# A change to a kernel

A Trainium2 kernel in raw Bass. Each change is traced through the code before it is run; then its result is given, and at the end why.

## The inputs

The reference program's inputs, by name, type and shape:

~~~text
x: float32 [1250, 1024]
src: int32 [20000]
dst: int32 [20000]
edge_type_8: int32 [20000]
L0_gnn_weight: float32 [8, 1024, 1024]
L0_gnn_root: float32 [1024, 1024]
L0_gnn_bias: float32 [1024]
L0_gnn_w_gate: float32 [2048, 1024]
L0_gnn_b_gate: float32 [1024]
L1_gnn_W: float32 [1024, 1024]
L1_gnn_b: float32 [1024]
~~~

## The kernel

This version passes the check below. Parts that the changes do not touch are left out, as marked.

~~~python
import concourse.bass as bass
from concourse import mybir
from contextlib import ExitStack
F32 = mybir.dt.float32
F32R = mybir.dt.float32r
F16 = mybir.dt.float16
BF16 = mybir.dt.bfloat16
I32 = mybir.dt.int32
U16 = mybir.dt.uint16
ALU = mybir.AluOpType
ACT = mybir.ActivationFunctionType
AXIS_X = mybir.AxisListType.X
P = 128
N, D, R, E = 1250, 1024, 8, 20000
NT = (N + P - 1) // P
NPAD = NT * P
LAST = N - (NT - 1) * P
KT = D // P
HW = 512
# ... lines 20 to 70 left out
        self.eng, self.sem, self.at = eng, sem, 0
    def link(self, ins):
        ins.then_inc(self.sem, 1)
        self.at = self.at + 1
        self.eng.wait_ge(self.sem, self.at)
def gnn_resnorm_kernel(nc, x, src, dst, edge_type, w_rel, w_root, b_root, w_gate, b_gate, w_gcn, b_gcn, out):
# ... lines 77 to 79 left out
    agg_d = dram("agg", (NPAD, HW))
# ... lines 81 to 87 left out
    with ctx:
# ... lines 89 to 110 left out
        WORK = place("WORK", [P, 7 * D], F32, "work")
# ... lines 112 to 115 left out
        xhi = XHI[:, :].rearrange("p (k n) -> p k n", k=KT)
        xlo = XLO[:, :].rearrange("p (k n) -> p k n", k=KT)
        rows_hi, rows_lo = (place(name, [P, KT * NPAD], F32, at_name)[:, :].rearrange("p (k n) -> p k n", k=KT)
                            for name, at_name in (("ROWS_HI", "xt_hi"), ("ROWS_LO", "xt_lo")))
        GCN = 2 * KT * HW
        gcn_hi = XHI[:, 0:GCN].rearrange("p (k n) -> p k n", k=KT)
        gcn_lo = XLO[:, D:D + GCN].rearrange("p (k n) -> p k n", k=KT)
        UT = GCN
        ut_hi, ut_lo = XHI[:, UT:UT + D], XLO[:, UT + D:UT + 2 * D]
        sp0_hi, sp0_lo = SPHI[:, 0:D], SPLO[:, 0:D]
        BIAS_GATE = place("BIAS_GATE", [P, D], F32, "xt_lo")
        GATE_UPPER = place("GATE_UPPER", [P, 2, D], F32, "w_hi")
        BIAS_GCN = place("BIAS_GCN", [P, D], F32, "xt_hi", 4 * NPAD * 4)
        wraw = place("WRAW", [P, 2 * KT * HW], F32, "w_lo")[:, :].rearrange("p (b k n) -> p b k n", b=2, k=KT)
        gcn_raw = place("GCNRAW", [P, GCN], F32, "xt_lo", D * 4)[:, :].rearrange("p (k n) -> p k n", k=KT)
        whi = WHI[:, :].rearrange("p (b k n) -> p b k n", b=2, k=KT)
        wlo = WLO[:, :].rearrange("p (b k n) -> p b k n", b=2, k=KT)
        hhi = WHI[:, :].rearrange("p (s n) -> p s n", s=KT)
        hlo = WLO[:, :].rearrange("p (s n) -> p s n", s=KT)
        sp_hi = SPHI[:, :].rearrange("p (r n) -> p r n", r=SLOTS)
        sp_lo = SPLO[:, :].rearrange("p (r n) -> p r n", r=SLOTS)
        HST_HI = place("HST_HI", [P, D], F32R, "stage")
        HST_LO = place("HST_LO", [P, D], F32R, "xt_hi", (UT + D) * 4)
        CIN = [place("CIN0", [P, NPAD], U16, "raw_w"), place("CIN1", [P, NPAD], U16, "stage")]
        U = WORK[:, 0:NT * HW].rearrange("p (g n) -> p g n", g=NT)
        COUNT = WORK[:, 0:NT * NPAD // 2].bitcast(U16)
        RAW2 = place("RAW2", [P, 2, HW], F32, "raw_w")
# ... lines 143 to 149 stand in the diff
        TANH_MAIN = place("TANH", [P, D], F32, "early")[:, :]
        TANH_SECOND = WORK[:, 5 * D:6 * D]
        GATE = [place("GATE", [P, D], F32, "split_hi", 4 * D)[:, :], WORK[:, 0:D]]
        TANH_ODD = WORK[:, D:2 * D]
        X1 = [place("X1", [P, D], F32, "split_lo", 4 * D)[:, :], WORK[:, 5 * D:6 * D]]
        HLAST = place("HLAST", [P, 2, D], F32R, "work")
        res = [WORK[:, (2 + b) * D:(3 + b) * D] for b in range(2)]
        result = [WORK[:, (5 + b) * D:(6 + b) * D] for b in range(2)]
        KEYHOT = place("KEYHOT", [P, 2, CHUNK, NKEY], F16, "split_hi")
        GRPHOT = place("GRPHOT", [P, 2, CHUNK, NT], F16, "split_hi", 2 * CHUNK * NKEY * 2)
        LOCHOT = place("LOCHOT", [P, 2, CHUNK, P], F16, "split_lo")
        LANEHOT = place("LANEHOT", [P, CHUNK, P], F16, "split_lo")
        SAME = place("SAME", [P, CHUNK, EPART], F16, "split_lo", 4 * KB)
        DSTHOT = place("DSTHOT", [P, HOTS, NCOL], BF16, "split_hi")
        SRCHOT = place("SRCHOT", [P, HOTS, P], BF16, "raw_w", KB)
        TALLY = place("TALLY", [P, 2, NCOL], I32, "split_hi", HOTS * NCOL * 2)
        WORTH = place("WORTH", [P, ETILES], F32, "raw_w")
        FIELDS = place("FIELDS", [P, 5, ETILES], I32, "split_lo")
        PADREC = place("PADREC", [P, ETILES, 4], I32, "split_hi")
        BEFORE = [place(f"BEFORE{b}", [P, CHUNKS, CHUNK, NT], F32, "work", b * 4 * ECOL * NT) for b in range(2)]
        EDGE_IN = place("EDGE_IN", [EROWS, 3, 2 * EPART], I32, "work", 4 * ECOL * NT)
        EDGE_F = place("EDGE_F", [EROWS, 3, 2 * EPART], F32, "work", 4 * ECOL * NT + 3 * KB)
        EDGE_LOC = place("EDGE_LOC", [EROWS, 2 * EPART], I32, "work")
        EDGE_16 = place("EDGE_16", [EROWS, 2, 2 * EPART], F16, "work", KB)
        KEY_PART = place("KEY_PART", [EPART, CHUNK, NKEY], F32, "work", 4 * ECOL * NT)
        GRP_PART = place("GRP_PART", [EPART, CHUNK, 2, NT], F32, "work", 4 * ECOL * NT + 4 * CHUNK * NKEY)
        fields_at = 8 * ECOL * NT
# ... lines 177 to 242 left out
        def sem(name):
            return ctx.enter_context(nc.semaphore(name))
# ... lines 245 to 281 left out
        src_fields = sem("src_fields")
        src_hot_ready = sem("src_hot_ready")
        cells_done = sem("cells_done")
        deg_max_ready = sem("deg_max_ready")
        deg_max_turned = sem("deg_max_turned")
        large_ready = sem("large_ready")
        cells_taken = sem("cells_taken")
        cells_added = sem("cells_added")
        count_out = sem("count_out")
        work_clear = sem("work_clear")
        rows_free = sem("rows_free")
        got = [sem(f"got{b}") for b in range(RAWS)]
        row_scaled = sem("row_scaled")
        row_added = sem("row_added")
        msg_hi = sem("msg_hi")
        msg_split = sem("msg_split")
        tri_ready = sem("tri_ready")
        tri_done = sem("tri_done")
        tri_added = sem("tri_added")
        agg_out = sem("agg_out")
        u0_in = [sem(f"u0_in{b}") for b in range(4)]
        u0_summed = sem("u0_summed")
        u0_turned = sem("u0_turned")
        u0_hi = sem("u0_hi")
        u0_split = sem("u0_split")
        upper_done = sem("upper_done")
        upper_taken = sem("upper_taken")
        bias_in = sem("bias_in")
# ... lines 310 to 315 stand in the diff
        gcn_high_done = sem("gcn_high_done")
        gcn_split = [sem(f"gcn_split{h}") for h in range(2)]
        mixed = sem("mixed")
        u_ready = sem("u_ready")
        u_turned = sem("u_turned")
        u_hi = sem("u_hi")
        u_split = sem("u_split")
        tanh_done = sem("tanh_done")
        z_done = sem("z_done")
        z_read = sem("z_read")
        x1_ready = sem("x1_ready")
        x1_turned = sem("x1_turned")
        x1_hi = sem("x1_hi")
        x1_split = sem("x1_split")
        x1_out = [sem(f"x1_out{b}") for b in range(2)]
        var_ready = sem("var_ready")
        rstd_ready = sem("rstd_ready")
        h_done = sem("h_done")
        h_hi = sem("h_hi")
        h_split = sem("h_split")
        h_out = sem("h_out")
        h_in = [sem(f"h_in{s}") for s in range(KT)]
        c_in = [sem(f"c_in{b}") for b in range(2)]
        c_high = sem("c_high")
        c_split = sem("c_split")
        conv_done = sem("conv_done")
        conv_read = sem("conv_read")
        res_in = [sem(f"res_in{b}") for b in range(2)]
# ... lines 344 to 348 left out
        dve_chain = sem("dve_chain")
        pool_chain = sem("pool_chain")
        block = ctx.enter_context(nc.Block())
        def tanh_of(t):
            if t == 1:
                return TANH_SECOND
            return TANH_ODD if t % 2 else TANH_MAIN
# ... lines 356 to 364 left out
        def gate_upper_of(t):
            if t == 1:
                return rows_hi.rearrange("p k n -> p (k n)")[:, 0:2 * D].rearrange("p (h n) -> p h n", h=2)[:, :, HW:D]
            return (X1[0] if t == 0 else GATE_UPPER[:, t % 2, :]).rearrange("p (h n) -> p h n", h=2)
# ... lines 369 to 388 left out
        def _(sp):
# ... lines 390 to 399 left out
                if t >= 2:
                    sp.wait_ge(x_turned, 2 * (t - 1))
                rows = min(P, N - t * P)
                sp.dma_start(XIN[0:rows, t % 2, :], x[t * P:t * P + rows, :]).then_inc(x_in[t % 2], 16)
            load_x(0)
            load_x(1)
            for k in range(KT):
                load_slice(0, k, w_rel[0], 0)
            for i, a in enumerate((src, dst, edge_type)):
                sp.dma_start(EDGE_IN[:, i, :], a.rearrange("(r q) -> r q", r=EROWS)).then_inc(edges_in, 16)
            load_x(2)
            load_x(3)
            for k in range(KT):
                load_slice(1, k, w_rel[1], 0)
                if 1 <= k < NT - 3:
                    load_x(3 + k)
            for h in range(2):
                for i in range(1 - h, R // 2):
                    for b in range(2):
                        weight = w_rel[bass.ds(2 * i + b, 1), :, :].rearrange("a p n -> (a p) n")
                        load_unit(2 * i + (b + h * R), b, weight, h)
            for n, (weight, h) in enumerate([(w_root, 0), (w_root, 1), (w_gate[D:2 * D], 0), (w_gate[D:2 * D], 1)]):
                load_unit(UNITS_Y + n, n % 2, weight, h)
            def load_gate_slice(b, s):
                k, h = b * (KT // 2) + s % (KT // 2), s // (KT // 2)
                sp.dma_start(wraw[:, b, s, :], w_gate[k * P:(k + 1) * P, h * HW:(h + 1) * HW]).then_inc(w_in[b][s], 16)
            root_d, gate_d, upper_d = (y_d[u * NPAD:(u + 2) * NPAD, :].rearrange("(h n) c -> n h c", h=2)
# ... lines 427 to 435 stand in the diff
                    sp.wait_ge(tri_done, 2 * NTRI)
                if t == 1:
                    sp.wait_ge(u_ready, 2)
                    sp.wait_ge(u0_turned, NT)
                if t == 2:
                    sp.wait_ge(upper_done, 2 * NT)
                for b in range(2):
                    sp.wait_ge(y_out[b], 16 * ((UNITS_Y + 4) * NT // 2 + t + 1))
                after(sp, mixed, t - 1)
                for rows, part in ((GATE[t % 2].rearrange("p (h n) -> p h n", h=2), gate_d), (gate_upper_of(t), upper_d)):
                    sp.dma_start(rows, part[bass.ds(t * P, P), :, :]).then_inc(gate_in[t % 2], 16)
            def load_rows(t):
                after(sp, mixed, t)
                rows = min(P, N - t * P)
                sp.dma_start(XROWS[0:rows, :], x[t * P:t * P + rows, :]).then_inc(rows_in, 16)
            def load_u0(t):
                after(sp, u0_summed, t - 3)
                for part, rows in ((rows_hi, agg_d[t * P:(t + 1) * P, :]),
                                   (rows_lo, y_d[(UNITS_Y * NT + t) * P:(UNITS_Y * NT + t + 1) * P, :])):
                    sp.dma_start(row_slot(part, t), rows.rearrange("p (k n) -> p k n", k=2)).then_inc(u0_in[t % 4], 16)
            for b in range(2):
                sp.wait_ge(y_out[b], 16 * (UNITS_Y + 2) * NT // 2)
            sp.wait_ge(agg_out, 16)
            for t in range(NT):
                landed((UNITS_Y + 3) * NT + max(0, t - 1) - 1)
                if t < KT:
                    load_gate_slice(0, t)
                if t > 4:
                    load_u0(t - 5)
            for t in range(NT // 2):
                sp.wait_ge(gemm_done, (UNITS_Y + 4) * NT)
                load_u0(t + NT // 2)
                load_gate_slice(1, t)
            for t in range(NT // 2, KT):
                sp.wait_ge(upper_done, 2 * (t - 2))
                load_gate_slice(1, t)
# ... lines 472 to 484 stand in the diff
                if t + 1 < NT:
                    load_gate(t + 1)
                load_rows(t)
                if t + 3 < NT:
                    load_u(t + 3)
            def load_c(d, b):
                after(sp, c_split, d - 1)
                sp.dma_start(CIN[b][:, :], count_d[:, bass.ds(d * NPAD, NPAD)]).then_inc(c_in[b], 16)
            def load_res(d, b):
                after(sp, out_ready, d - 1)
                sp.dma_start(res[b], x1_d[bass.ds(d * P, P), :]).then_inc(res_in[b], 16)
            sp.wait_ge(tanh_done, NT)
            load_c(0, 0)
            sp.wait_ge(z_done, NT)
            sp.wait_ge(z_read, NT)
            for s in range(KT):
                sp.wait_ge(h_out, 32 * (s + 1))
                sp.dma_start(hhi[:, s, :].bitcast(F32), hhi_d[s * P:(s + 1) * P, :]).then_inc(h_in[s], 16)
                sp.dma_start(hlo[:, s, :].bitcast(F32), hlo_d[s * P:(s + 1) * P, :]).then_inc(h_in[s], 16)
            load_c(1, 1)
            for b in range(2):
                sp.wait_ge(x1_out[b], 16 * NT // 2)
            sp.wait_ge(h_done, NT)
            sp.dma_start(BIAS_GCN[:, :], b_gcn.partition_broadcast(P)).then_inc(bias1_in, 16)
            for b in range(2):
                load_res(b, b)
            for i in range(1, NT // 2):
# ... lines 512 to 515 left out
        def _(pool):
# ... lines 517 to 545 left out
            def scatter_half(i, b, peeled):
                if not peeled:
                    pool.wait_ge(scattered[b], i * (16 * RING))
                col = bass.ds(i * (2 * RING) + b * RING, RING)
# ... lines 550 to 553 left out
                for j in range(RING):
                    pool.indirect_dma_start(
                        out=rec_d, out_offset=bass.IndirectOffsetOnAxis(ap=IDX[0:EPART, b, j:j + 1], axis=0),
# ... lines 557 to 583 left out
            def bias_into_sums(run):
                pool.dma_start(U[:, 0, :], b_root[run * HW:(run + 1) * HW].partition_broadcast(P)).then_inc(bias_in, 16)
# ... lines 586 to 593 left out
            for run in range(2):
# ... lines 595 to 597 left out
                for tile in range(ETILES):
# ... lines 599 to 601 left out
                    pool.indirect_dma_start(
                        out=raw[slot], out_offset=None, in_=y_d[0:(run + 1) * YROWS, :],
                        in_offset=bass.IndirectOffsetOnAxis(ap=REC[:, tile, 0:1], axis=0),
                        bounds_check=(run + 1) * YROWS - 1, oob_is_err=False).then_inc(got[slot], 16)
                if run == 0:
                    pool.wait_ge(tri_added, NTRI)
                    pool.dma_start(agg_d[0:NPAD, :].rearrange("(g p) n -> p g n", p=P), U).then_inc(agg_out, 16)
# ... lines 609 to 630 left out
        def _(pe):
# ... lines 632 to 784 left out
            def turn_u(t):
                pe.wait_ge(u_ready, t + 1)
                after(pe, u_split, t)
                for k in range(KT // 2):
                    last = pe.transpose(PM[:, 0, k * P:(k + 1) * P], USUM[:, HW + k * P:HW + (k + 1) * P], IDENT[:, :])
                last.then_inc(u_turned, 1)
            def gate(t, h):
# ... lines 792 to 798 left out
                after(pe, z_read, t if t > 2 else t - 1)
# ... lines 800 to 809 left out
            def turn_x1(t):
                pe.wait_ge(x1_ready, t + 1)
                after(pe, x1_split, t)
                for k in range(KT):
                    last = pe.transpose(PM[:, 2 + k // 4, (k % 4) * P:(k % 4 + 1) * P], X1[t % 2][:, k * P:(k + 1) * P], IDENT[:, :])
                last.then_inc(x1_turned, 1)
            def conv_in(t, h):
                if h == 0:
                    pe.wait_ge(x1_split, t + 1)
                    if t == 0:
                        pe.wait_ge(z_read, 2)
                    elif t == NT - 2:
                        pe.wait_ge(z_read, NT)
# ... lines 823 to 837 left out
            gate(0, 0)
            gate(0, 1)
            turn_u(2)
            gate(1, 0)
            gate(1, 1)
            gate(2, 0)
            turn_x1(0)
            gate(2, 1)
# ... lines 846 to 848 left out
            gate(3, 0)
            for i in range(1, NT - 3):
                turn_x1(i)
                gate(i + 2, 1)
# ... lines 853 to 855 left out
                gate(i + 3, 0)
            turn_x1(NT - 3)
            gate(NT - 1, 1)
# ... lines 859 to 919 left out
        def _(act):
# ... lines 921 to 935 left out
            def store_y(i, jt):
# ... lines 937 to 939 left out
                act.dma_start(y_d[bass.ds(q * P, P), :], STAGE[:, b, :]).then_inc(y_out[b], 16)
# ... lines 941 to 998 left out
                for s in range(start, end):
                    if s % 2 == 0:
                        tile_end(s)
                    if s > STEPS_GEMM:
                        take_upper(s - STEPS_GEMM - 1)
                        store_upper(s - STEPS_GEMM - 1)
                    for tri in tris.get(s, ()):
                        if run is None:
                            take_counts(tri)
                        else:
                            message(tri, run)
            x_high(0)
            for k in range(KT):
                if k == 2:
                    x_high(1)
                act.wait_ge(w_in[0][k], 16)
                w_high(k, whi[:, 0, :, :], wraw[:, 0, :, :])
            for jt in range(TILES_BODY - 1):
                evac(0, jt)
                store_y(0, jt)
                if jt + 2 < NT:
                    x_high(jt + 2)
                w_high_next(0, jt)
            steps(SUBSTEPS, RUN0_FROM - LEAD, COUNT_TRIS)
            act.wait_ge(sorted_in, 16)
            steps(RUN0_FROM - LEAD, RUN1_FROM - LEAD, ahead(RUN0_TRIS), 0)
            steps(RUN1_FROM - LEAD, TURN0_STEP, ahead(RUN1_TRIS), 1)
            def gcn_high(h, ks):
                cols = slice(h * HW, (h + 1) * HW)
                for k in ks:
                    if h == 1 and k == 0:
                        act.wait_ge(z_read, 1)
                    act.wait_ge(gcn_in[2 * h + k // (KT // 2)], 16)
                    nc.scalar.activation(gcn_hi[:, k, cols], gcn_raw_of(h, slice(k, k + 1))[:, 0, :], ACT.Copy).then_inc(gcn_high_done, 1)
            def u_high(t):
                act.wait_ge(u_turned, t + 1)
                if t > 1:
                    act.wait_ge(z_done, t if t > 2 else t - 1)
                nc.scalar.activation(u_parts(t)[0], PM[:, 0, :], ACT.Copy).then_inc(u_hi, 1)
            def tanh_u(t):
                act.wait_ge(u_ready, t + 1)
                if t not in (1, 3):
                    after(act, mixed, t - 1)
                nc.scalar.activation(tanh_of(t), USUM, ACT.Tanh).then_inc(tanh_done, 1)
            def h_high(t, d0, d1):
                act.wait_ge(h_done, t + 1)
                act.wait_ge(dinv_src_ready, 2)
                for half, d_ap in ((0, d0), (1, d1)):
                    nc.scalar.activation(d_ap, PG[:, h_bank(t) + half, :], ACT.Copy, scale=DINV_SRC[:, bass.ds(t, 1)]).then_inc(h_hi, 1)
            def x1_high(t):
                act.wait_ge(x1_turned, t + 1)
                if t == 0:
                    act.wait_ge(z_done, 2)
                elif t == NT - 2:
                    act.wait_ge(z_done, NT)
                else:
                    act.wait_ge(h_done, t if t < NT - 2 else t - 1)
                for half in range(2):
                    nc.scalar.activation(x1_parts(t)[0][:, half * HW:(half + 1) * HW], PM[:, 2 + half, :], ACT.Copy).then_inc(x1_hi, 1)
                act.dma_start(x1_d[bass.ds(t * P, P), :], X1[t % 2]).then_inc(x1_out[t % 2], 16)
            def h_store(t):
                act.wait_ge(h_split, t + 1)
                act.dma_start(hhi_d[bass.ds(t * P, P), :], HST_HI[:, :].bitcast(F32)).then_inc(h_out, 16)
                act.dma_start(hlo_d[bass.ds(t * P, P), :], HST_LO[:, :].bitcast(F32)).then_inc(h_out, 16)
            def staged_h(t):
                if t == 0:
                    for b in range(2):
                        act.wait_ge(y_out[b], 16 * (UNITS_Y + 6) * NT // 2)
                after(act, h_out, t * 32)
                h_high(t, HST_HI[:, 0:HW], HST_HI[:, HW:D])
            u_high(0)
            tanh_u(0)
            steps(TURN0_STEP, STEPS_ALL - 1)
            gcn_high(0, range(EARLY))
            steps(STEPS_ALL - 1, STEPS_ALL)
            u_high(1)
            tanh_u(1)
            gcn_high(0, range(EARLY, KT))
            steps(STEPS_ALL, STEPS_ALL + 1)
            u_high(2)
            gcn_high(1, range(KT // 2, KT))
            tanh_u(2)
            gcn_high(1, range(KT // 2))
            x1_high(0)
            for i in range(NT - 3):
                if i > 0:
                    x1_high(i)
                    h_store(i - 1)
                u_high(i + 3)
                tanh_u(i + 3)
                staged_h(i)
            x1_high(NT - 3)
            h_store(NT - 4)
            x1_high(NT - 2)
            staged_h(NT - 3)
            h_store(NT - 3)
            x1_high(NT - 1)
            h_high(NT - 2, HLAST[:, 0, 0:HW], HLAST[:, 0, HW:D])
            def counts_high(d, b):
                act.wait_ge(c_in[b], (d - b) * 8 + 16)
                act.wait_ge(h_done, NT if d > 0 else NT - 1)
                if d == 0:
                    act.wait_ge(x1_out[0], 16 * NT // 2)
                after(act, conv_done, d - 1)
                nc.scalar.activation(counts_of(d, b)[0].rearrange("p (s n) -> p s n", s=NT),
                                     CIN[b][:, :].rearrange("p (n s) -> p s n", s=NT), ACT.Copy).then_inc(c_high, 1)
            counts_high(0, 0)
            h_high(NT - 1, ut_hi[:, 0:HW], ut_hi[:, HW:D])
            counts_high(1, 1)
            act.wait_ge(h_out, 32 * KT)
            for b in range(2):
                act.wait_ge(x1_out[b], 16 * NT // 2)
            def store(d, b, rows):
                act.wait_ge(out_ready, d + 1)
                if rows == P:
                    act.dma_start(out[bass.ds(d * P, P), :], result[b]).then_inc(out_done[b], 16)
# ... lines 1115 to 1125 left out
        def _(dve):
# ... lines 1127 to 1159 left out
            def edge_fields():
# ... lines 1161 to 1168 left out
                V.scalar_tensor_tensor(KEY[:, :], T_GRPF[:, :], float(R), T_TYPE, ALU.mult, ALU.add)
                V.scalar_tensor_tensor(REC[0:EPART, 0:ECOL, 0], T_TYPE, float(NPAD), T_SRC, ALU.mult, ALU.add)
                link(V.scalar_tensor_tensor(REC[0:EPART, 0:ECOL, 3], T_GRPF[:, :], 2048.0, T_SRC, ALU.mult, ALU.add))
# ... lines 1172 to 1191 left out
            def degrees():
# ... lines 1193 to 1196 left out
                link(V.tensor_scalar(T10[:, 0, :], DEG[:, :], 1.0 / PER, None, ALU.mult))
# ... lines 1198 to 1211 left out
            def group_starts():
# ... lines 1213 to 1218 left out
                link(V.scalar_tensor_tensor(CARRY[:, :, :], T10[:, 3, :].unsqueeze(1).to_broadcast([P, CHUNKS, NT]), float(PER),
                                            CARRY[:, :, :], ALU.mult, ALU.add))
# ... lines 1221 to 1224 left out
            def windows():
# ... lines 1226 to 1229 left out
                link(V.tensor_scalar(GROUP[:, 1, :], BASE_I[0:1, :], float(NT), None, ALU.mult))
                link(V.tensor_scalar(BASE_I[:, :], BASE_I[:, :], P - 1, None, ALU.bitwise_and))
                link(V.tensor_scalar(MASK[:, 1, :], BASE_I[:, :], LANE[:, 0:1], None, ALU.is_gt))
                link(V.tensor_scalar(MASK[:, 0, :], MASK[:, 1, :], -1.0, 1.0, ALU.mult, ALU.add))
# ... lines 1234 to 1245 left out
            def ranks_a(c):
# ... lines 1247 to 1250 left out
                link(V.tensor_tensor(same, same, LESS[:, :].unsqueeze(1).to_broadcast([EPART, CHUNK, EPART]), ALU.mult))
# ... lines 1252 to 1254 left out
            def shares(c):
                dve.wait_ge(looked_up, c + 1)
                V.tensor_tensor(GRP_PART[:, :, :, :], PM[0:EPART, 0, 0:2 * CHUNK * NT].rearrange("p (e a g) -> p e a g", e=CHUNK, a=2),
                                GRPHOT[0:EPART, 0, :, :].unsqueeze(2).to_broadcast([EPART, CHUNK, 2, NT]), ALU.mult)
                V.tensor_tensor(KEY_PART[:, 0:12, :].rearrange("p (b e) k -> p b (e k)", b=2), PM[0:EPART, 1:3, 0:6 * NKEY],
                                KEYHOT[0:EPART, 0, 0:12, :].rearrange("p (b e) k -> p b (e k)", b=2), ALU.mult)
                link(V.tensor_tensor(KEY_PART[:, 12:CHUNK, :].rearrange("p e k -> p (e k)"), PM[0:EPART, 3, 0:4 * NKEY],
                                     KEYHOT[0:EPART, 0, 12:CHUNK, :].rearrange("p e k -> p (e k)"), ALU.mult))
                V.tensor_reduce(FIRST[:, :], GRP_PART[:, :, :, :].rearrange("p e a g -> p e (a g)"), AXIS_X, ALU.add)
                link(V.tensor_reduce(SHARE[:, :], KEY_PART[:, :, :], AXIS_X, ALU.add))
            def positions(c):
# ... lines 1266 to 1268 left out
                link(V.tensor_scalar(O_THIRD[:, :], O_POS[:, :], 1.0, 1.0 / PER, ALU.subtract, ALU.mult))
                link(V.tensor_scalar(O_ROW[:, :], O_THIRD[:, :], ROUND, ROUND, ALU.add, ALU.subtract))
                V.tensor_copy(O_LANE[:, :], O_ROW[:, :])
                link(V.scalar_tensor_tensor(O_THIRD[:, :], O_ROW[:, :], -float(PER), O_POS[:, :], ALU.mult, ALU.add))
                V.tensor_scalar(O_TILE[:, :], O_LANE[:, :], 7, None, ALU.logical_shift_right)
                link(V.tensor_scalar(O_LANE[:, :], O_LANE[:, :], P - 1, None, ALU.bitwise_and))
                link(V.scalar_tensor_tensor(O_THIRD[:, :], O_TILE[:, :], float(PER), O_THIRD[:, :], ALU.mult, ALU.add))
                V.scalar_tensor_tensor(ADDR[:, cols], O_LANE[:, :], float(ETILES), O_THIRD[:, :], ALU.mult, ALU.add).then_inc(pos_ready, 1)
# ... lines 1277 to 1312 left out
            def clear_counts():
                link(V.memset(WORK[:, 0:NT * NPAD // 2].bitcast(I32), 0))
                for g in range(NT):
                    own = COUNT[:, g * NPAD:(g + 1) * NPAD].rearrange("p (n s) -> p n s", s=NT)[:, :, g]
                    last = V.tensor_scalar(own, IDENT[:, :], 1.0 if g % 2 else 2.0, None, ALU.mult)
                link(last)
            def count_setup():
# ... lines 1320 to 1328 left out
                link(V.scalar_tensor_tensor(t_far, t_dst, float(P), REC[:, :, 2].bitcast(F32), ALU.mult, ALU.add))
                V.tensor_scalar(WORTH[:, :], t_odd, float(HIGH_CELL - 1), 1.0, ALU.mult, ALU.add)
                link(V.tensor_tensor(t_far.rearrange("p (t e) -> p t e", e=PER), t_far.rearrange("p (t e) -> p t e", e=PER),
                                     BASE[:, :].unsqueeze(2).to_broadcast([P, NTRI, PER]), ALU.subtract))
                link(V.scalar_tensor_tensor(CELL[:, :], t_far, float(NT // 2), t_half, ALU.mult, ALU.add))
            def count_hot(tri):
                after(dve, cells_done, tri - 1)
                for e in range(PER):
                    tile = PER * tri + e
                    last = V.tensor_scalar(DSTHOT[:, tile % HOTS, :], COLS[:, :], CELL[:, tile:tile + 1], WORTH[:, tile:tile + 1],
                                           ALU.is_equal, ALU.mult)
                last.then_inc(hot_ready, 1)
            def count_add(tri):
                at = dve.value_load(GROUP[0:1, 1, tri:tri + 1], min_val=0, max_val=(NPAD - P - 1) * NT)
                dve.wait_ge(cells_taken, tri + 1)
                acc = COUNT[:, bass.ds(at, P * NT)]
# ... lines 1345 to 1349 left out
                if tri + 1 < NTRI:
                    count_hot(tri + 1)
                else:
                    count_add(tri)
            def add_row(tri, e, run):
                row, n = run * ETILES + PER * tri + e, run * NTRI + tri
                this = raw[row % RAWS]
                dve.wait_ge(got[row % RAWS], 16 * (row // RAWS + 1))
                if e == 1:
                    dve.wait_ge(row_scaled, n + 1)
                else:
                    dve.wait_ge(row_added, (PER - 1) * n + e - 1)
                V.scalar_tensor_tensor(this, this, REC[:, PER * tri + e, 1:2].bitcast(F32), raw[(row - 1) % RAWS], ALU.mult,
                                       ALU.add).then_inc(row_added, 1)
            def msg_low(tri, run):
                row, slot = run * ETILES + PER * tri + PER - 1, tri % SLOTS
                dve.wait_ge(msg_hi, run * NTRI + tri + 1)
                V.tensor_tensor(sp_lo[:, slot, :], raw[row % RAWS], sp_hi[:, slot, :].bitcast(F32),
                                ALU.subtract).then_inc(msg_split, 1)
            def first_part(tri):
                return dve.value_load(GROUP[0:1, 0, tri:tri + 1], min_val=0, max_val=NT - 2)
            def msg_add(tri, run, part, following=None):
                dve.wait_ge(tri_done, tri + (run * NTRI + 1))
                for m in range(2):
                    acc = U[:, bass.ds(part, 2), :][:, m, :]
                    last = V.scalar_tensor_tensor(acc, PM[:, tri % SLOTS, :], MASK[:, m, tri:tri + 1], acc, ALU.mult, ALU.add)
                last.then_inc(tri_added, 1)
                part = None if following is None else first_part(following)
# ... lines 1378 to 1384 stand in the diff
                part = first_part(done) if done >= 0 else None
                for e in range(2, PER):
                    add_row(tri, e, run)
                if done >= 0:
                    msg_add(done, run, part)
                msg_low(tri, run)
            def last_adds(run):
                part = first_part(NTRI - (SLOTS - 1))
                for tri in range(NTRI - (SLOTS - 1), NTRI):
                    part = msg_add(tri, run, part, tri + 1 if tri + 1 < NTRI else None)
            def u0_sum(t):
                dve.wait_ge(u0_in[t % 4], 32 * (t // 4 + 1))
                rows = row_slot(rows_hi, t)
                V.tensor_tensor(rows, rows, row_slot(rows_lo, t), ALU.add).then_inc(u0_summed, 1)
            def u0_low(t):
                dve.wait_ge(u0_hi, t + 1)
                V.tensor_tensor(turned_slot(xlo, t), PG[:, 0, :].rearrange("p (k n) -> p k n", n=P),
                                turned_slot(xhi, t).bitcast(F32), ALU.subtract).then_inc(u0_split, 1)
            def upper_gate_work(s):
                t, odd = divmod(s - (STEPS_GEMM - 7), 2)
                if 0 <= t < NT and not odd:
                    u0_sum(t)
                t, odd = divmod(s - (STEPS_GEMM - 2), 2)
                if 0 <= t < NT and not odd:
                    u0_low(t)
            def steps(start, end, tris={}, tri_step=None, messages={}, run=None):
                for s in range(start, end):
                    for tri in tris.get(s, ()):
# ... lines 1413 to 1429 left out
            def start_sums(run):
                dve.wait_ge(bias_in, run * 16 + 16)
                V.tensor_copy(U[:, 1:NT, :], U[:, 0:1, :].to_broadcast([P, NT - 1, HW])).then_inc(work_clear, 1)
                dve.wait_ge(work_clear, run + 1)
            clear_counts()
            steps(2 * SORT_TILES + 1, SETUP_STEP)
            count_setup()
            count_hot(0)
            steps(SETUP_STEP, SUMS0_STEP, COUNT_TRIS, count_step)
            for row in raw[:4]:
                V.memset(row, 0.0)
            dve.wait_ge(count_out, 16)
            for row in raw[4:]:
                last = V.memset(row, 0.0)
            last.then_inc(rows_free, 1)
            start_sums(0)
            steps(SUMS0_STEP, RUN0_FROM - LEAD)
            dve.wait_ge(dinv_ready, 1)
            even_odd = DINV[:, :].rearrange("p (a b) -> p a b", b=2)
            for b, worth in enumerate((0.5, 1.0)):
                V.tensor_scalar(DINV_SRC[:, :].rearrange("p (a b) -> p a b", b=2)[:, :, b], even_odd[:, :, b], worth, None,
                                ALU.mult).then_inc(dinv_src_ready, 1)
            dve.wait_ge(deg_max_turned, 1)
            link(V.tensor_reduce(DEG_MAX[0:1, :], PM[0:1, 3, 0:P], AXIS_X, ALU.max))
            V.tensor_scalar(LARGE[:, :], DEG_MAX[0:1, :], float(EXACT), None, ALU.is_gt).then_inc(large_ready, 1)
            steps(RUN0_FROM - LEAD, RUN0_TO, messages=ahead(RUN0_TRIS), run=0)
            last_adds(0)
            steps(RUN0_TO, ROWS1_STEP)
            V.tensor_scalar(REC[:, :, 0], REC[:, :, 0], float(YROWS), None, ALU.add).then_inc(rows_free, 1)
            steps(ROWS1_STEP, RUN1_FROM - LEAD)
# ... lines 1460 to 1472 stand in the diff
                dve.wait_ge(gcn_high_done, k + 1)
                V.tensor_tensor(gcn_lo[:, k, 0:HW], gcn_raw_of(0, slice(k, k + 1))[:, 0, :], gcn_hi[:, k, 0:HW].bitcast(F32),
                                ALU.subtract).then_inc(gcn_split[0], 1)
            def gcn_low_right(n):
                k = (n + KT // 2) % KT
                dve.wait_ge(gcn_high_done, KT + n + 1)
                V.tensor_tensor(gcn_lo[:, k, HW:D], gcn_raw[:, k, HW:D], gcn_hi[:, k, HW:D].bitcast(F32),
                                ALU.subtract).then_inc(gcn_split[1], 1)
            def u_low(t):
                high, low = u_parts(t)
                dve.wait_ge(u_hi, t + 1)
                V.tensor_tensor(low, PM[:, 0, :], high.bitcast(F32), ALU.subtract).then_inc(u_split, 1)
            def norm(y, ready, t):
                for h in range(2):
                    last = V.bn_stats(STATS[:, h, :], y[:, h * HW:(h + 1) * HW])
                link(last)
                norm_from_stats(y, ready, t)
            def norm_from_stats(y, ready, t):
                dve.sem_inc(passed_dve, 1)
                link(V.bn_aggr(MV[:, :], STATS[:, :, :].rearrange("p a b -> p (a b)")))
                V.tensor_scalar(VAR[:, :], MV[:, 1:2], EPS, None, ALU.add).then_inc(var_ready, 1)
                dve.wait_ge(rstd_ready, t + 1)
                V.tensor_scalar(y, y, MV[:, 0:1], RSTD[:, 0:1], ALU.subtract, ALU.mult).then_inc(ready, 1)
            def gate_bias(t):
                gate = GATE[t % 2]
                dve.wait_ge(gate_in[t % 2], t // 2 * 32 + 32)
                if t == 0:
                    dve.wait_ge(bias_gate_in, 16)
                halves = gate.rearrange("p (h n) -> p h n", h=2)
                link(V.tensor_tensor(halves, halves, gate_upper_of(t), ALU.add))
                link(V.tensor_tensor(gate, gate, BIAS_GATE[:, :], ALU.add))
            def make_z(t):
                bank, gate = z_bank(t), GATE[t % 2]
                dve.wait_ge(z_done, t + 1)
                V.tensor_tensor(gate[:, 0:HW], PG[:, bank, :], gate[:, 0:HW], ALU.add)
                V.tensor_tensor(gate[:, HW:D], PG[:, bank + 1, :], gate[:, HW:D], ALU.add).then_inc(z_read, 1)
            def less_rows(t):
                tanh = tanh_of(t)
# ... lines 1511 to 1524 stand in the diff
            def h_low(t, high, low):
                dve.wait_ge(h_hi, t * 2 + 2)
                sc = DINV_SRC[:, bass.ds(t, 1)]
                V.scalar_tensor_tensor(low[:, 0:HW], PG[:, h_bank(t), :], sc, high[:, 0:HW].bitcast(F32), ALU.mult, ALU.subtract)
                V.scalar_tensor_tensor(low[:, HW:D], PG[:, h_bank(t) + 1, :], sc, high[:, HW:D].bitcast(F32), ALU.mult,
                                       ALU.subtract).then_inc(h_split, 1)
            def x1_low(t):
                high, low = x1_parts(t)
                dve.wait_ge(x1_hi, t * 2 + 2)
                V.tensor_tensor(low[:, 0:HW], PM[:, 2, :], high[:, 0:HW].bitcast(F32), ALU.subtract)
# ... lines 1535 to 1543 stand in the diff
                gcn_low(k)
            u_low(1)
# ... lines 1546 to 1555 stand in the diff
                gcn_low_right(n)
            make_u(3)
            for i in range(NT - 3):
                if i == 0:
                    less_rows(1)
                    mix(1)
                    gate_bias(2)
                    make_z(2)
                    u_low(3)
                    norm(X1[1], x1_ready, 1)
                else:
                    make_z(i + 2)
                    u_low(i + 3)
                    less_rows(i + 1)
# ... lines 1570 to 1581 stand in the diff
            blend(NT - 1)
            h_low(NT - 3, HST_HI[:, :], HST_LO[:, :])
            x1_low(NT - 1)
            def counts_low(d, b):
                dve.wait_ge(c_high, d + 1)
                high, low = counts_of(d, b)
                V.tensor_tensor(low.rearrange("p (s n) -> p s n", s=NT), CIN[b][:, :].rearrange("p (n s) -> p s n", s=NT),
                                high.bitcast(F32).rearrange("p (s n) -> p s n", s=NT), ALU.subtract).then_inc(c_split, 1)
            def finish(d, b):
                y = result[b]
                if d == NT - 1:
                    finish_halves(d, b)
                    return
                dve.wait_ge(conv_done, d + 1)
                after(dve, out_done[b], (d - b) * 8)
                for h in range(2):
                    last = V.scalar_tensor_tensor(y[:, h * HW:(h + 1) * HW], PG[:, 2 * b + h, :], DINV[:, bass.ds(d, 1)],
                                                  BIAS_GCN[:, h * HW:(h + 1) * HW], ALU.mult, ALU.add)
                last.then_inc(conv_read, 1)
                dve.wait_ge(conv_read, d + 1)
                dve.wait_ge(res_in[b], (d - b) * 8 + 16)
                link(V.scalar_tensor_tensor(y, y, 0.0, res[b], ALU.max, ALU.add))
                norm(y, out_ready, d + NT)
            def finish_halves(d, b):
                y = result[b]
                after(dve, out_done[b], (d - b) * 8)
                dve.wait_ge(res_in[b], (d - b) * 8 + 16)
                for h in range(2):
                    half = y[:, h * HW:(h + 1) * HW]
                    dve.wait_ge(conv_done, d + h + 1)
                    link(V.scalar_tensor_tensor(half, PG[:, 2 * b + h, :], DINV[:, d:d + 1], BIAS_GCN[:, h * HW:(h + 1) * HW],
                                                ALU.mult, ALU.add))
# ... lines 1614 to 1652 left out
~~~

## The check

Each version is built for the chip and then run in the instruction-level simulator with its race detector on. The run must end, and the outputs must be finite and agree with the reference within bounds. A version can fail by a data race, a semaphore race, a deadlock, NaN or inf, wrong values, a read of memory that it has not written, or a refusal by the build. The simulator fills memory that was never written with NaN and refuses most reads of bytes that still belong to an earlier tile. The race detector takes semaphore waits and drains, with what follows from them, as order. Queue order serves between TensorE's matmuls and transposes, except in the row-tile case below; on another engine it does not order a compute instruction's write after an earlier compute instruction's read, whatever the distance. It also counts as data races, when nothing orders them, two engines on one PSUM bank and 32-partition quadrant, reads included; two matmuls from different row tiles of one tiling mode into one bank and quadrant; and two Pool instructions in which different Q7 cores both read or both write the same 16 partitions, the cores being counted from each operand's start partition. A wait on an engine's compute instruction covers its earlier compute instructions. Most reads of SBUF or PSUM bytes last written under another tensor's name are refused, padding included.

## Change 1, to the kernel above

~~~diff
--- before.py
+++ after.py
@@ -143,7 +143,7 @@
         RAW3 = place("RAW3", [P, 2, HW], F32, "early")
         raw = [RAW2[:, 0, :], RAW2[:, 1, :], RAW3[:, 0, :], RAW3[:, 1, :]] + [WORK[:, 5 * D + r * HW:5 * D + (r + 1) * HW] for r in range(4)]
         XIN = WORK[:, 5 * D:7 * D].rearrange("p (r n) -> p r n", r=2)
-        ROOT = WORK[:, 6 * D:7 * D]
+        ROOT, ROOT_SECOND = WORK[:, 6 * D:7 * D], WORK[:, 5 * D:6 * D]
         USUM = place("USUM", [P, D], F32, "raw_w")[:, :]
         SUMS = place("SUMS", [P, HW], F32, "onehot")[:, :]
         XROWS = place("XROWS", [P, D], F32, "records")[:, :]
@@ -310,6 +310,7 @@
         bias_gate_in = sem("bias_gate_in")
         sums0_in = sem("sums0_in")
         u_in = sem("u_in")
+        second_u_in = sem("second_u_in")
         gate_in = [sem(f"gate_in{b}") for b in range(2)]
         rows_in = sem("rows_in")
         gcn_in = [sem(f"gcn_in{c}") for c in range(4)]
@@ -427,9 +428,11 @@
                                        for u in (UNITS_Y, UNITS_Y + 2, UNITS_Y + 4))
             def load_root(t):
                 sp.dma_start(ROOT.rearrange("p (h n) -> p h n", h=2), root_d[bass.ds(t * P, P), :, :]).then_inc(u_in, 16)
+            def load_sums(t):
+                sp.dma_start(SUMS, agg_d[bass.ds(t * P, P), :]).then_inc(u_in, 16)
             def load_u(t):
                 after(sp, u_ready, t)
-                sp.dma_start(SUMS, agg_d[bass.ds(t * P, P), :]).then_inc(u_in, 16)
+                load_sums(t)
                 load_root(t)
             def load_gate(t):
                 if t == 0:
@@ -472,13 +475,17 @@
             sp.wait_ge(row_added, (PER - 1) * (2 * NTRI - 1))
             load_root(0)
             sp.wait_ge(msg_split, 2 * NTRI - 1)
+            sp.dma_start(ROOT_SECOND.rearrange("p (h n) -> p h n", h=2), root_d[P:2 * P, :, :]).then_inc(second_u_in, 16)
             sp.dma_start(USUM[:, 0:HW], agg_d[0:P, :]).then_inc(sums0_in, 16)
             sp.wait_ge(u0_summed, NT)
             sp.dma_start(BIAS_GATE[:, :], b_gate.partition_broadcast(P)).then_inc(bias_gate_in, 16)
             load_gate(0)
-            load_u(1)
+            sp.dma_start(SUMS, agg_d[P:2 * P, :]).then_inc(second_u_in, 16)
+            sp.wait_ge(u_ready, 1)
             load_rows(0)
-            load_u(2)
+            load_root(2)
+            sp.wait_ge(u_ready, 2)
+            load_sums(2)
             load_gate(1)
             load_u(3)
             for t in range(1, NT):
@@ -1378,7 +1385,7 @@
                 dve.wait_ge(tri_added, tri + (run * NTRI + 1))
                 return part
             def message_step(tri, run):
-                if run == 1 and tri == 0:
+                if run == 1 and tri == 2:
                     start_sums(1)
                 add_row(tri, 1, run)
                 done = tri - (SLOTS - 1)
@@ -1460,13 +1467,17 @@
             steps(RUN1_FROM - LEAD, RUN1_TO, messages=ahead(RUN1_TRIS), run=1)
             last_adds(1)
             def make_u(t):
-                dve.wait_ge(u_in, t * 32 + 16)
+                if t == 1:
+                    dve.wait_ge(second_u_in, 32)
+                else:
+                    dve.wait_ge(u_in, 16 + max(t - 1, 0) * 32)
                 if t == 0:
                     dve.wait_ge(sums0_in, 16)
                 after(dve, u_turned, t)
                 after(dve, tanh_done, t)
-                V.tensor_tensor(USUM[:, 0:HW], USUM[:, 0:HW] if t == 0 else SUMS, ROOT[:, 0:HW], ALU.add)
-                V.tensor_tensor(USUM[:, HW:D], U[:, t, :], ROOT[:, HW:D], ALU.add).then_inc(u_ready, 1)
+                root = ROOT_SECOND if t == 1 else ROOT
+                V.tensor_tensor(USUM[:, 0:HW], USUM[:, 0:HW] if t == 0 else SUMS, root[:, 0:HW], ALU.add)
+                V.tensor_tensor(USUM[:, HW:D], U[:, t, :], root[:, HW:D], ALU.add).then_inc(u_ready, 1)
             def gcn_low(k):
                 if k == 0:
                     dve.wait_ge(upper_done, KT)
@@ -1511,14 +1522,18 @@
                 dve.wait_ge(tanh_done, t + 1)
                 dve.wait_ge(rows_in, t * 16 + 16)
                 link(V.tensor_tensor(tanh, tanh, XROWS, ALU.subtract))
-            def mix(t):
-                y, gate = X1[t % 2], GATE[t % 2]
+            def mix_gate(t):
+                gate = GATE[t % 2]
                 dve.wait_ge(z_read, t + 1)
+                link(V.tensor_tensor(gate, gate, tanh_of(t), ALU.mult))
+            def mix_rows(t):
                 after(dve, x1_turned, t - 1)
                 after(dve, x1_out[t % 2], t // 2 * 16)
-                link(V.tensor_tensor(gate, gate, tanh_of(t), ALU.mult))
-                link(V.scalar_tensor_tensor(y, XROWS, 2.0, gate, ALU.mult, ALU.add))
+                link(V.scalar_tensor_tensor(X1[t % 2], XROWS, 2.0, GATE[t % 2], ALU.mult, ALU.add))
                 dve.sem_inc(mixed, 1)
+            def mix(t):
+                mix_gate(t)
+                mix_rows(t)
             def blend(t):
                 mix(t)
                 norm(X1[t % 2], x1_ready, t)
@@ -1535,9 +1550,9 @@
                 V.tensor_tensor(low[:, HW:D], PM[:, 3, :], high[:, HW:D].bitcast(F32), ALU.subtract).then_inc(x1_split, 1)
             make_u(0)
             steps(RUN1_TO, TURN0_STEP + 1)
-            gate_bias(0)
             u_low(0)
             make_u(1)
+            gate_bias(0)
             steps(TURN0_STEP + 1, STEPS_ALL + 2)
             less_rows(0)
             for k in range(EARLY):
@@ -1546,10 +1561,11 @@
             make_u(2)
             for k in range(EARLY, KT):
                 gcn_low(k)
+            make_z(0)
+            mix(0)
+            u_low(2)
+            norm(X1[0], x1_ready, 0)
             gate_bias(1)
-            make_z(0)
-            u_low(2)
-            blend(0)
             make_z(1)
             x1_low(0)
             for n in range(KT):
@@ -1570,12 +1586,17 @@
                     blend(i + 1)
                 if i + 4 < NT:
                     make_u(i + 4)
+                else:
+                    less_rows(NT - 2)
                 h_low(i, HST_HI[:, :], HST_LO[:, :])
-                x1_low(i + 1)
-                if i + 3 < NT:
+                if i + 4 < NT:
+                    x1_low(i + 1)
                     gate_bias(i + 3)
-            less_rows(NT - 2)
-            blend(NT - 2)
+            mix_gate(NT - 2)
+            x1_low(NT - 3)
+            mix_rows(NT - 2)
+            norm(X1[NT % 2], x1_ready, NT - 2)
+            gate_bias(NT - 1)
             make_z(NT - 1)
             x1_low(NT - 2)
             less_rows(NT - 1)
~~~

### Trace

1. The hunks, in order:
   - `ROOT_SECOND` names `WORK[5D:6D]`.
   - Semaphore `second_u_in` is new.
   - `load_sums` is split out of `load_u`.
   - SP now loads root tile 1 to `ROOT_SECOND`, loads sums tile 1 with no `u_ready` wait, and splits tile 2 into root and sums.
   - `start_sums(1)` moves from tri 0 to tri 2.
   - `make_u` gets new thresholds and a new root operand.
   - `mix` splits into `mix_gate` and `mix_rows`.
   - `gate_bias(0)` moves after `make_u(1)`.
   - `make_z(0)`, `mix(0)`, `u_low(2)` and `norm(X1[0])` move ahead of `gate_bias(1)`.
   - The tail for tiles 7, 8 and 9 is reordered.

2. Is `WORK[5D:6D]` free when root tile 1 lands? It holds `raw[4]` and `raw[5]`. `E` = 20000 with `EDGE_IN [EROWS, 3, 2*EPART]` fits 80 rows of 250, so EPART is 125 and ECOL is 160. `REC[0:EPART, 0:ECOL, 0]` then needs ETILES of at least 160, in threes; it is 186, with NTRI 62 (the constants are left out). The last rows 369, 370, 371 use slots 1, 2, 3; rows 366, 367, 368 use slots 6, 7, 0; rows 363 to 365 use slots 3, 4, 5. That matches the old loads, which fill only `ROOT` (slots 6, 7) and `USUM[:, 0:HW]` (slot 0). `msg_split >= 123` follows the reads of slots 4 and 5 on DVE, and ACT's read precedes `msg_hi`. The region is free.

3. Is that data written? `root_d` tile 1 lies in units UNITS_Y and UNITS_Y+1, and SP has waited `y_out[b]` for `16 * (UNITS_Y + 2) * NT // 2`. The later writer of the same bytes, `tanh_u(1)` to `TANH_SECOND`, waits `u_ready` 2, raised by the second read of `ROOT_SECOND`. Closed.

4. Can `SUMS` ("onehot") be overwritten early without `u_ready` 1? The load stands after `load_gate(0)`, which executes `sp.wait_ge(tri_done, 2 * NTRI)`, so the one-hot matmuls are complete. `make_u(0)` reads `USUM`, not `SUMS`. Closed.

5. Counts. `second_u_in` gets 16 + 16 and the wait is 32. `u_in` gets 16 from root 0, 32 after root 2, 48 after sums 2, and 80 after `load_u(3)`. The waits are 16 at t=0, 48 at t=2, 80 at t=3, and 272 at t=9; the total is 16 + 8*32 = 272. Root 2 is issued after `u_ready` 1, and `load_u(3)` after `u_ready` 3, so no later increment can meet an earlier wait. `load_sums(2)` follows `u_ready` 2, after tile 1's read of `SUMS`.

6. Does `start_sums(1)` at tri 2 come too late? The first run-1 `msg_add` happens at tri = SLOTS-1. SLOTS is left out; `PM[:, tri % SLOTS, :]` and the four-bank `PM` suggest 4, giving tri 3, and even with 3 the call precedes `msg_add` in the step. `add_row` and `msg_low` of tris 0 and 1 touch only raw rows, `REC` and the split buffers. The Pool lines that might wait on `work_clear` are left out, and nothing printed waits on it elsewhere.

7. Moved `gate_bias(0)`: it uses `GATE[0]`, `X1[0]` and `BIAS_GATE`. `u_low(0)` and `make_u(1)` need `u_hi` 1, `u_turned` 1, `tanh_done` 1 and `second_u_in` 32, none of which comes from `gate_bias(0)`. No cycle is seen.

8. Moved `gate_bias(1)`: which bytes does it read? `gate_upper_of(1)` is `rows_hi ... [:, 0:2 * D]` split into h=2 and cut to `[:, :, HW:D]`. `ROWS_HI` starts at the base of `xt_hi`, so these are floats 512:1024 and 1536:2048 of it.

9. Who else writes those bytes? `gcn_hi` is `XHI[:, 0:GCN]`, with 8 rows of 1024 floats. `gcn_high(0, ...)` writes columns 0:512 and misses them. `gcn_high(1, ...)` writes columns 512:1024 of each k: k=0 covers 512:1024 and k=1 covers 1536:2048, exactly the two halves. `XHI` and `ROWS_HI` cover the same place, as `x1`/gcn reuse of `xt_hi` in the printed offsets indicates; the line that places `XHI` itself is left out.

10. What orders ACT behind `gate_bias(1)`? `gcn_high` has `if h == 1 and k == 0: act.wait_ge(z_read, 1)`. Before the change, DVE ran `gate_bias(1)` and then `make_z(0)`, whose last op raises `z_read` to 1. That wait covered the earlier reads on DVE.

11. After the change DVE runs `make_z(0)` (z_read = 1), `mix(0)` (mixed = 1), `u_low(2)`, `norm(X1[0])`, then `gate_bias(1)`. The guard is now met four calls before the read.

12. Does another ACT wait stand in? The ACT order is `u_high(2)` (`z_done` 1), `gcn_high(1, range(4, 8))`, `tanh_u(2)`, `gcn_high(1, range(4))`. `tanh_u(2)` waits `u_ready` 3 and `mixed` 1, both met before `gate_bias(1)`. The remaining waits are `u_turned` 3, and `gcn_in[3]` and `gcn_in[2]` for loads of raw weights; the lines that issue these loads are left out, but nothing printed ties any of the three to `gate_bias(1)`, and the explicit `z_read` guard at k=0 would be idle if it did. `norm` needs `rstd_ready`, which no printed ACT call raises between these points, so it does not hold ACT back.

13. Consequence: once `mixed` is 1, ACT may write `gcn_hi[:, 0, HW:D]` and then k=1, while DVE is still in `u_low(2)` or in `norm`, before `halves + gate_upper_of(1)` is read. Nor does anything order the SP load of that gate upper half (`gate_in[1]`) before the ACT write, since ACT waits on no `gate_in` and DVE's own wait on `gate_in[1]`, in `gate_bias(1)`, now comes after the DVE increments that ACT counts. The Trainium skill's overview says engines are independent and synchronize only through semaphores; no chain exists here. The gate sums of tile 1 could also take weight values.

14. Tail: at i=6, `less_rows(8)` and `h_low(6)` run, then `mix_gate(8)`, `x1_low(7)`, `mix_rows(8)` and `norm(X1[0], ..., 8)`. `x1_turned` 7 and `x1_out[0]` 64 remain ahead of the write of `X1[0]`. `gate_bias(9)` comes before `make_z(9)`. Each tile has one `x1_low`. No fault is seen.

15. Weighing: the new buffer and its counts hold. The broken guard is an unordered pair on every schedule, ACT's write of `gcn_hi` k=0 and k=1 upper columns against DVE's read of the tile 1 gate rows. Wrong values could follow, but the race detector would meet the missing order first. The forecast is a data race.

Verdict before the run: it fails with a data race (chance of passing: 8 in 100).

### Result

The version failed with a data race.

~~~text
RaceCondition: Single-core race (core 0)
WRITE(XHI_49) without proper synchronization with prior op READ(ROWS_HI_58) which is DVE instruction #1518, but this WRITE is only synchronized with DVE instructions through #1511.
Prior Instruction I-22465 : DVE TensorTensor wait:S[gate_in1]>=32 out=[dt.float32@WORK_53_set:[[7168, 128], [1, 1024]]] in=[dt.float32@WORK_53_set:[[7168, 128], [1, 1024]], dt.float32@ROWS_HI_58_set+512:[[10240, 128], [1024, 2], [1, 512]]] op=AluOpType.add  update:S[dve_chain]++1
Current Instruction I-15764 : ACT Activation wait:S[gcn_in2]>=16 out=[dt.float32r@XHI_49_set+512:[[10240, 128], [1, 512]]] in=[dt.float32@GCNRAW_64_set+512:[[8192, 128], [1, 512]], 0, 1, 0] func=ActivationFunctionType.Copy  update:S[gcn_high_done]++1
~~~

## Trying a fix

Steps 8 to 13 found this fault: `XHI_49` at +512 is `gcn_hi` row k=0, and `ROWS_HI_58` at +512 is the tile 1 gate half. The ACT write is covered through DVE #1511, but the read is #1518. The guard must count a `z_read` raised after `gate_bias(1)`: the second, from `make_z(1)`.

~~~diff
--- before.py
+++ after.py
@@ -1035,5 +1035,5 @@
                 for k in ks:
                     if h == 1 and k == 0:
-                        act.wait_ge(z_read, 1)
+                        act.wait_ge(z_read, 2)
                     act.wait_ge(gcn_in[2 * h + k // (KT // 2)], 16)
                     nc.scalar.activation(gcn_hi[:, k, cols], gcn_raw_of(h, slice(k, k + 1))[:, 0, :], ACT.Copy).then_inc(gcn_high_done, 1)
~~~

`make_z(1)` follows `gate_bias(1)` on DVE, so `z_read` 2 covers the read, and through `gate_in[1]` the SP load before it. The risk is a deadlock: the count needs `gate(1, 1)` on PE and `norm` of tile 0, and nothing printed for either needs the held ACT writes. `x1_high(0)` already waits for `z_done` 2. A second fault in the reordered tail, where `gate_bias(9)` moved behind `norm` of tile 8, is the smaller remaining risk. Chance of passing: 86 in 100.

The patched version passed the check.

The pass confirms that `z_read` 2 orders the pair and that the wait does not deadlock; the patched version was not run on a chip. The fault is cured and no hunk undone, but the write of the upper columns at k=0, and ACT's later work, is held through `make_z(1)`. Part of `gate` and the lines that raise `rstd_ready` are left out, so the printed code alone did not rule out a deadlock before the run. "must count a `z_read`" is too strong: a semaphore raised after `gate_bias(1)`'s first add would also serve. The tail hunks were not tested alone.

## Why change 1 failed

The deciding rule comes from the message and the check: between two engines only semaphore waits and drains, with what follows from them, give order. In the passing kernel DVE ran `gate_bias(1)` before `make_z(0)`, so ACT's old count of `z_read` covered that read.

A chip is exposed too: the Trainium skill's overview says engines synchronize only through semaphores and calls unsynced access a real hazard. Wrong gate values there were not run.

The trace in hindsight. Steps 8 to 13 decided it. The result settles the doubt of step 12: the reported ACT write waits on `gcn_in2` and still lacks the order. It also shows the two names sharing bytes, which step 9 took from indirect evidence. Step 2 (EPART, ECOL, ETILES, NTRI) and step 6 (SLOTS) rested on left-out constants, and the message does not test them. The k=1 overlap and the gate load against ACT's write in step 13 were not reported separately. In the patched version `z_read` 2 covers both, because `gate_bias(1)` waits on `gate_in[1]` before it reads.

To carry over. When calls on one engine are reordered around an increment, list every wait on that semaphore elsewhere and check which earlier reads and writes it silently covered, above all where two tensor names are placed on the same bytes.
